# A change to a kernel

A Trainium2 kernel in raw Bass. Each change is traced through the code before it is run; then its result is given, and at the end why.

## The inputs

From the reference program:

~~~python
kernel_name = 'mk_macaron_d1_jaxref_r8_187b8b'
~~~

The reference program's inputs, by name, type and shape:

~~~text
L0_attn_x: float32 [4, 1024, 128]
L0_attn_Wq: float32 [128, 128]
L0_attn_Wk: float32 [128, 128]
L0_attn_Wv: float32 [128, 128]
L0_attn_Wo: float32 [128, 128]
L0_ffn_wqkv: float32 [2, 128, 1536]
L0_ffn_q_scale: float32 [2, 64]
L0_ffn_k_scale: float32 [2, 64]
L0_ffn_wo: float32 [2, 512, 128]
L0_ffn_ln_g: float32 [2, 128]
L0_ffn_ln_b: float32 [2, 128]
L0_ffn_w1: float32 [2, 128, 682]
L0_ffn_b1: float32 [2, 682]
L0_ffn_w2: float32 [2, 341, 128]
L0_ffn_b2: float32 [2, 128]
~~~

## The kernel

This version passes the check below. Parts that the changes do not touch are left out, as marked.

~~~python
from contextlib import ExitStack
import numpy as np
import concourse.bass as bass
from concourse import mybir
F32 = mybir.dt.float32
BF16 = mybir.dt.bfloat16
I32 = mybir.dt.int32
ALU = mybir.AluOpType
ACT = mybir.ActivationFunctionType
AX = mybir.AxisListType.X
P = 128
B, S = 4, 1024
NT = S // P
TOK = B * S
FH, FD = 8, 64
INNER = FH * FD
PAIRS = FH // 2
WIN = 64
UNITS = 2 * PAIRS
DEPTH = 2
HID = 341
CH = 3
CHN = [min(P, HID - P * j) for j in range(CH)]
GH, GD = 16, 8
STACK = 96
LN_EPS = 1e-5
ROOT_BITS = 0x5f3759df
BLOCKS = 8
CW = TOK // BLOCKS
HEADS = B * GH
TURN = 4
CHUNKS = [(i, c) for i in range(NT) for c in range(1 + i // 4)]
VW = GD + 1
class Count:
    def __init__(self, sem, per, by=1, first=1):
        self.sem, self.per, self.by, self.first = sem, per, by, first
    def at(self, layer, n, c):
        return (layer * NT + n) * (self.per * self.by) + (self.first + c * self.by)
def need(eng, count, layer, n, c):
    v = count.at(layer, n, c)
    if not isinstance(v, int) or v > count.first:
        eng.wait_ge(count.sem, v)
def program(nc, x, wqkv, qkscale, wo, w1, w2, cols, rope_cos, rope_sin, bandmask, identb_d, identf_d,
            gw, g_cos, g_sin, causal, stack_tail, out):
    ctx = ExitStack()
    with ctx:
        def sb(name, shape, dt=F32):
            return ctx.enter_context(nc.sbuf_tensor(name, shape, dt))
        def sem(name):
            return ctx.enter_context(nc.semaphore(name))
# ... lines 51 to 93 left out
        ps = [ctx.enter_context(nc.psum_tensor(f"ps{i}", [P, 2, 512], F32)) for i in range(2)]
        psr = ctx.enter_context(nc.psum_tensor("psr", [P, 4, 512], F32))
# ... lines 96 to 101 left out
        parts = [t[:].rearrange("p a u k -> p (a u k)").bitcast(BF16)[:, 0:6 * CW].rearrange("p (a j t) -> p a j t", a=2, j=3)
                 for t in (pr, prT)]
        kst, qst = [t[:].rearrange("p a u k -> p (a u k)").bitcast(BF16).rearrange("p (u t) -> p u t", u=TURN)
                    for t in (pr, prT)]
        v_all = y_att[:].rearrange("p b t -> p (b t)")[:, 4:4 + TOK]
        o_all = y_mid[:].rearrange("p b t -> p (b t)")[:, 4:4 + TOK]
        pT = [t1[:, 0, :], t1[:, 1, 0:896], t2[:, 0, 0:768], t2[:, 1, 0:640],
              qkn[:, 0, 0:512], qkn[:, 0, 512:896], qkn[:, 1, 0:256], qkn[:, 1, 256:384]]
        acc = psr[:, 2:4, :]
        acc_sb = sqk
        causal_s = sb("causal_s", [P, 2, P], BF16)
        vh = sb("vh", [P, 2, NT, VW])
# ... lines 114 to 119 left out
        scratch = nc.dram_tensor("scratch", (2, HEADS, 3, GD, S), BF16, kind="Internal").ap()
# ... lines 121 to 186 left out
        N_MEMSET = 12
# ... lines 188 to 198 left out
        gparts_out = [sem(f"gparts_out{u}") for u in range(2)]
        st_in = [sem(f"st_in{u}") for u in range(TURN)]
        tail_in = sem("tail_in")
        p1_ps = one("p1_ps", len(CHUNKS))
# ... lines 203 to 209 left out
        nT_sb = one("nT_sb", 1)
        nT_in = [sem(f"nT_in{u}") for u in range(TURN)]
        p2_ps = one("p2_ps", NT)
        p2_exp = one("p2_exp", NT)
        vh_done = one("vh_done", 1)
        pv_ps = one("pv_ps", 2)
        acc_done = one("acc_done", 1)
        fin_ps = one("fin_ps", 1)
        osum_done = one("osum_done", 1)
        orec_done = one("orec_done", 1)
# ... lines 220 to 226 left out
        credits = {
# ... lines 228 to 230 left out
            "scalar": [sq_done, qkt_sb, pt_sb, o2_sb, v_sb, exp_done, hq_done, lnv_done, rstd_done,
                       gelu_done, p2_exp, acc_done],
            "tensor": [qk_ps, v_ps, qkt_ps, pt_ps, o2_ps, s_ps, wo_ps, mean_ps, var_ps, g_ps, a_ps, w2_ps,
                       p1_ps, nT_ps, p2_ps, pv_ps, fin_ps],
            "gpsimd": [t2_done, p_norm],
        }
        def steps(eng, step, layer0):
            for lay in range(layer0, layer0 + DEPTH):
                for n in range(2):
                    step((layer0, lay, n))
                with eng.Fori(2, NT - 1) as n:
                    step((layer0, lay, n))
                step((layer0, lay, NT - 1))
            for n in range(2):
                step((layer0, layer0 + DEPTH, n))
        def back(cur, d):
            layer0, lay, n = cur
            if not isinstance(n, int):
                return lay, n - d
            t = (lay - layer0) * NT + n - d
            return (layer0 + t // NT, t % NT) if 0 <= t < DEPTH * NT else None
        def item(cur, s, lag):
            return (back(cur, 0), s - lag) if s >= lag else (back(cur, 1), s - lag + B)
        def head_steps(eng, step):
            for i in range(TURN):
                step(i, i)
            with eng.Fori(1, HEADS // TURN) as g:
                for u in range(TURN):
                    step(g * TURN + u, u)
            for u in range(3):
                step(HEADS + u, u)
        def live(i, back):
            return not isinstance(i, int) or back <= i < HEADS + back
        def ring1(i, u):
            jobs = [("max", i, c) for c in range(len(CHUNKS))] if live(i, 0) else []
            if live(i, 1):
                jobs.insert(8, ("nT", i - 1, 0))
            first = (u + 1) % 2 if not isinstance(i, int) or i else 0
            return [(*job, (first + n) % 2) for n, job in enumerate(jobs)]
        def ring1_free(eng, i, jobs, n):
            if n < 2:
                kind, head, c = "max", i - 1, len(CHUNKS) - 2 + n
                if isinstance(head, int) and head < 0:
                    return
            else:
                kind, head, c, _ = jobs[n - 2]
            need(eng, p1_max if kind == "max" else nT_sb, 0, head, c + 1)
        def ring2(i, u):
            jobs = [("exp", i - 2, kt) for kt in range(NT)] if live(i, 2) else []
            if live(i, 3):
                jobs.insert(4, ("fin", i - 3, 0))
            first = (u + 1) % 2 if not isinstance(i, int) or i > 2 else 0
            return [(*job, (first + n) % 2) for n, job in enumerate(jobs)]
        def ring2_free(eng, i, jobs, n):
            if n < 2:
                kind, head, c = "exp", i - 3, NT - 2 + n
                if isinstance(head, int) and head < 0:
                    return
            else:
                kind, head, c, _ = jobs[n - 2]
            need(eng, p2_exp if kind == "exp" else osum_done, 0, head, c + 1)
        RING = [(s, kind, i) for s in range(B) for kind, i in (("qkt", 0), ("qkt", 1), ("pt", 0), ("pt", 1), ("o2", 0), ("o2", 1))]
        RING_LAG = {"qkt": 1, "pt": 2, "o2": 2}
        RING_FREE = {"qkt": qkt_sb, "pt": pt_sb, "o2": o2_sb}
        def bank_of(s, kind, i):
            return RING.index((s, kind, i)) % 3
        def ring_free(eng, cur, s, kind, i):
            at = RING.index((s, kind, i))
            for places in range(3, 3 * len(RING), 3):
                gone, j = divmod(len(RING) - 1 - at + places, len(RING))
                slot, kind_j, i_j = RING[len(RING) - 1 - j]
                lag = RING_LAG[kind_j]
                tile = back(cur, gone + (slot < lag))
                if tile is not None:
                    need(eng, RING_FREE[kind_j], *tile, 2 * ((slot - lag) % B) + i_j + 1)
                    return
        SHARED = [("v", 0, 0, v_sb), ("g", 0, 2, gelu_done), ("g", 1, 2, gelu_done), ("g", 2, 2, gelu_done),
# ... lines 308 to 311 left out
        def shared_free(eng, cur, name, number=0):
            at = [job[:2] for job in SHARED].index((name, number))
            for places in range(1, 3 * len(SHARED)):
                gone, j = divmod(len(SHARED) - 1 - at + places, len(SHARED))
                _, number_j, d, frees = SHARED[len(SHARED) - 1 - j]
                tile = back(cur, gone + d)
                if tile is not None:
                    need(eng, frees, *tile, number_j + 1)
                    return
        block = ctx.enter_context(nc.Block())
        def turn_at(i, u, per, first):
            if isinstance(i, int):
                return (i // TURN) * per + first
            return (i - u) * (per // TURN) + first
        @block.sync
        def _(sp):
# ... lines 328 to 337 left out
            def load_attention(lay):
                l = lay % DEPTH
                if lay == DEPTH:
                    sp.wait_ge(w_ps, NT)
                need(sp, v_ps, lay, 0, 0)
                need(sp, qk_ps, lay, 0, 0)
                sp.dma_start(wqkv_s[:], wqkv[l]).then_inc(wqkv_in, 16)
                need(sp, tab_scaled, lay, 0, 0)
                sp.dma_start(scl[:], qkscale[l]).then_inc(scl_in, 16)
            def load_wo(lay):
                need(sp, wo_ps, lay, 0, 0)
                sp.dma_start(wo_s[:], wo[lay % DEPTH].rearrange("(j p) n -> p j n", p=P)).then_inc(wo_in, 16)
            def load_mlp(lay):
                l = lay % DEPTH
                need(sp, a_ps, lay, 0, 0)
                sp.dma_start(w1_s[:], w1[l]).then_inc(w1_in, 16)
                need(sp, w2_ps, lay, 0, 0)
                sp.dma_start(w2_s[:, 0:2, :], w2[l, 0:2 * P, :].rearrange("(j p) n -> p j n", p=P)).then_inc(w2_in, 16)
                sp.dma_start(w2_s[0:CHN[2], 2, :], w2[l, 2 * P:HID, :]).then_inc(w2_in, 16)
                need(sp, yo_done, lay, 0, 0)
                sp.dma_start(cols_s[:], cols[l]).then_inc(w2_in, 16)
            def step(cur):
                layer0, lay, n = cur
                if lay > layer0 and lay < layer0 + DEPTH and isinstance(n, int) and n == 0:
                    load_attention(lay)
                for s in range(B):
                    if back(cur, 0) is not None:
                        tile = back(cur, 0)
                        need(sp, v_sb, *tile, s + 1)
                        sp.dma_start(vprev[WIN:P, s, :], vown[0:WIN, s, :]).then_inc(v_hi[s].sem, 16)
                    tile, b = item(cur, s, 2)
                    if tile is not None:
                        need(sp, o2_ps, *tile, 2 * b + 2)
                        sp.dma_start(vprev[0:WIN, b, :], vown[WIN:P, b, :]).then_inc(v_lo[b].sem, 16)
                if lay > layer0 and lay < layer0 + DEPTH and isinstance(n, int) and n < 2:
                    (load_wo, load_mlp)[n](lay)
            sp.wait_ge(memsets, N_MEMSET)
# ... lines 375 to 394 left out
            for u in range(2):
                sp.wait_ge(gparts_out[u], 96 * (B + 1))
            for u in range(TURN):
                sp.dma_start(kst[3 * 3 * GD:STACK, u, :], stack_tail[0]).then_inc(tail_in, 16)
            def load_stacks(i, u):
                need(sp, pv_ps, 0, i - TURN + 1, 0) if live(i, TURN) else None
                src = scratch[0, bass.ds(i, 1), :, :, :].rearrange("o j d t -> (o j d) t").unsqueeze(0)
                sp.dma_start(qst[0:9 * GD, u, :], src.broadcast_to([3, 3 * GD, S])).then_inc(st_in[u], 16)
                sp.dma_start(qst[9 * GD:STACK, u, :], stack_tail[1]).then_inc(st_in[u], 16)
                for j in range(3):
                    sp.dma_start(kst[3 * GD * j:3 * GD * (j + 1), u, :],
                                 scratch[1, bass.ds(i, 1), j, :, :].broadcast_to([3, GD, S])).then_inc(st_in[u], 16)
            def store_max(i, u):
                need(sp, nT_sb, 0, i, 1)
                sp.dma_start(qst[9 * GD:9 * GD + 3, u, :], nT[:, u % 2, :]).then_inc(nT_in[u], 16)
            def head_step(i, u):
                if live(i, 0):
                    load_stacks(i, u)
                if live(i, 2):
                    store_max(i - 2, (u - 2) % TURN)
            for i in range(TURN):
                head_step(i, i)
            with sp.Fori(1, HEADS // TURN) as g:
                for u in range(TURN):
                    head_step(g * TURN + u, u)
            for i in range(HEADS, HEADS + 2):
                head_step(i, i % TURN)
            load_attention(DEPTH)
            load_wo(DEPTH)
# ... lines 424 to 432 left out
        def _(pe):
# ... lines 434 to 444 left out
            def norm(k, src):
                base = 1 + k * BLOCKS
                with pe.Fori(0, BLOCKS // 2) as i:
                    for u in range(2):
                        pe.wait_ge(n_cen, base + 2 * i)
                        pe.matmul(ps_qk[:, u, :], ones[:], src[:, bass.ds((2 * i + u) * CW, CW)],
                                  start=True, stop=True).then_inc(n_mean, 1)
                    for u in range(2):
                        pe.wait_ge(n_sq, k * BLOCKS + 2 * i + u + 1)
                        pe.matmul(ps_s[:, u, :], ones[:], t1[:, u, 0:CW], start=True, stop=True).then_inc(n_var, 1)
            xf = xT[:, :, :].rearrange("p b t -> p (b t)")
            def step(cur):
                tile0, tile1, tile2 = (back(cur, d) for d in range(3))
                def project_v(s):
                    shared_free(pe, cur, "v", s)
                    pe.matmul(psm[:], hs[:, s, :], wqkv_s[:, 2 * INNER:], start=True, stop=True).then_inc(v_ps.sem, 1)
                def project_qk(s):
                    if s == 0:
                        if isinstance(tile0[1], int) and tile0[1] == 0:
                            pe.wait_ge(wqkv_in, 16 * (tile0[0] + 1))
                        need(pe, hs_ready, *tile0, 2)
                    need(pe, qkn_done, *tile0, s)
                    for j in range(2):
                        last = pe.matmul(ps_qk[:, j, :], hs[:, s, :], wqkv_s[:, j * INNER:(j + 1) * INNER],
                                         start=True, stop=True)
                    last.then_inc(qk_ps.sem, 1)
                def turn_qk(s):
                    tile, b = item(cur, s, 1)
                    if tile is None:
                        return
                    need(pe, rot_done, *tile, b + 1)
                    for j in range(2):
                        ring_free(pe, cur, s, "qkt", j)
                        for i in range(PAIRS):
                            last = pe.transpose(psr[:, bank_of(s, "qkt", j), i * P:(i + 1) * P],
                                                t1[:, b % 2, j * INNER + i * P:j * INNER + (i + 1) * P], identf[:])
                        last.then_inc(qkt_ps.sem, 1)
                def scores(s):
# ... lines 483 to 490 left out
                    for j in range(PAIRS):
                        for w in range(2):
                            last = pe.matmul(ps_s[:, j // 2, ((j % 2) * 2 + w) * P:((j % 2) * 2 + w + 1) * P],
                                             qbd[:, b % 2, j, w, :], kT[:, b, j, w * WIN:w * WIN + P],
                                             start=False, stop=(j % 2 == 1 and w == 1), skip_group_check=True)
                    last.then_inc(s_ps.sem, 1)
                def turn_probs(s):
# ... lines 498 to 522 left out
                def gate(j):
                    if tile2 is None:
                        return
                    if j == 0:
                        pe.wait_ge(w1_in, 16 * (tile2[0] + 1))
                        need(pe, hn_done, *tile2, 2)
                    shared_free(pe, cur, "g", j)
                    pe.matmul(psm[0:CHN[j], :], w1_s[:, HID + j * P:HID + j * P + CHN[j]], hn[:],
                              start=True, stop=True).then_inc(g_ps.sem, 1)
                def linear(j):
                    if tile2 is None:
                        return
                    shared_free(pe, cur, "a", j)
                    pe.matmul(psm[0:CHN[j], :], w1_s[:, j * P:j * P + CHN[j]], hn[:],
                              start=True, stop=True).then_inc(a_ps.sem, 1)
                def out_mlp():
                    if tile2 is None:
                        return
                    pe.wait_ge(w2_in, 48 * (tile2[0] + 1))
                    shared_free(pe, cur, "w2")
                    for j in range(CH):
                        last = pe.matmul(psm[:], w2_s[0:CHN[j], j, :], act_t[0:CHN[j], j, :], start=(j == 0), stop=(j == CH - 1))
                    last.then_inc(w2_ps.sem, 1)
                def out_attention():
                    if tile1 is None:
                        return
                    pe.wait_ge(wo_in, 16 * (tile1[0] + 1))
                    need(pe, o2_sb, *tile1, 2 * B)
                    shared_free(pe, cur, "wo")
                    for j in range(PAIRS):
                        last = pe.matmul(psm[:], wo_s[:, j, :], oT[:, j, :, :], start=(j == 0), stop=(j == PAIRS - 1))
                    last.then_inc(wo_ps.sem, 1)
                def mean():
                    if tile1 is None:
                        return
                    need(pe, h1_done, *tile1, 2)
                    shared_free(pe, cur, "mean")
                    pe.matmul(psm[:], ones[:], h1[:], start=True, stop=True).then_inc(mean_ps.sem, 1)
                def variance():
                    if tile1 is None:
                        return
                    need(pe, hq_done, *tile1, 1)
                    shared_free(pe, cur, "var")
                    pe.matmul(psm[:], ones[:], hq[:], start=True, stop=True).then_inc(var_ps.sem, 1)
                for s in range(B):
                    if tile0 is not None:
                        project_qk(s)
                        project_v(s)
                    turn_qk(s)
                    if s == 0:
                        gate(0)
                    if s == 1:
                        linear(0)
                    if s == 2:
                        out_attention()
                    turn_probs(s)
                    if s == 0:
                        gate(1)
                    if s == 1:
                        linear(1)
                    if s == 3:
                        variance()
                    scores(s)
                    if s == 0:
                        gate(2)
                    if s == 1:
                        linear(2)
                    weigh_values(s)
                    if s == 1:
                        out_mlp()
                    if s == 2:
                        mean()
            pe.wait_ge(xt_sb, NT + 2)
            norm(0, xf)
            steps(pe, step, 0)
            need(pe, yo_done, DEPTH, 0, 0)
            norm(1, xf)
            pe.wait_ge(gw_in, 48)
            with pe.Fori(0, B) as b:
                for u in range(2):
                    pe.wait_ge(gz_done, 2 * b + u + 1)
                    pe.wait_ge(grot, 2 * (2 * b + u) + 1)
                    for j in range(2):
                        pe.matmul(ps_qk[:, j, :], gw_s[:, j, :], zs[u], start=True, stop=True)
                    for j in range(2):
                        last = pe.matmul(ps_s[:, j, :], gw_s[:, 2 + j, :], zs[u], start=True, stop=True)
                    last.then_inc(gqk_ps, 1)
                    pe.wait_ge(gv_sb, 2 * b + u + 1)
                    for i in range(4):
                        last = pe.matmul(psr[:, u, i * P:(i + 1) * P], zs[u][:, i * P:(i + 1) * P], gw_s[:, 4, :],
                                         start=True, stop=True)
                    last.then_inc(gv_ps, 1)
            pe.wait_ge(tail_in, 16 * TURN)
            pe.wait_ge(gv_sb, 2 * B + 2)
            pe.wait_ge(grot, 4 * B + 1)
            def max_job(i, u, c, bank):
                t, half = CHUNKS[c]
                lo, hi = half * 512, min((t + 1) * P, (half + 1) * 512)
                diag = hi == (t + 1) * P
                last = pe.matmul(psr[:, bank, 0:hi - lo], qst[0:STACK, u, t * P:(t + 1) * P], kst[0:STACK, u, lo:hi],
                                 start=True, stop=not diag)
                if diag:
                    last = pe.matmul(psr[:, bank, hi - lo - P:hi - lo], identb[:], causal_s[:, 0, :], start=False, stop=True)
                last.then_inc(p1_ps.sem, 1)
            def exp_job(i, u, kt, bank):
                if kt == 0:
                    pe.wait_ge(nT_in[u], turn_at(i, u, 16, 16))
                where = (ps_qk, ps_s)[bank]
                n = S - kt * P
                for lo in range(0, n, 512):
                    hi = min(n, lo + 512)
                    last = pe.matmul(where[:, lo // 512, 0:hi - lo], kst[0:STACK, u, kt * P:(kt + 1) * P],
                                     qst[0:STACK, u, kt * P + lo:kt * P + hi], start=True, stop=lo > 0)
                    if lo == 0:
                        last = pe.matmul(where[:, 0, 0:P], identb[:], causal_s[:, 1, :], start=False, stop=True)
                last.then_inc(p2_ps.sem, 1)
            def products(i, u, part, half):
                if part == 0 and half == 0:
                    need(pe, vh_done, 0, i, 1)
                    pe.wait_ge(zero_done, 1)
                    need(pe, acc_done, 0, i, 0)
                need(pe, p2_exp, 0, i, 4 * part + 4)
                for kt in range(4 * part, 4 * part + 4):
                    lo = max(kt * P, half * 512)
                    c = kt % 4
                    last = pe.matmul(acc[32 * c:32 * c + VW, half, lo - half * 512:512], vh[:, u % 2, kt, :],
                                     pT[kt][:, lo - kt * P:(half + 1) * 512 - kt * P],
                                     start=(part == 0), stop=(part == 1 or half == 0), skip_group_check=True)
                if half == 1:
                    last.then_inc(pv_ps.sem, 1)
            ORDER = "m0 e0 m1 e1 m2 m3 e2 m4 e3 m5 p00 m6 e4 m7 p01 e5 m8 e6 m9 e7 m10 e8 m11 m12 p11".split()
            def head_step(i, u):
                jobs1, jobs2 = ring1(i, u), ring2(i, u)
                if live(i, 0):
                    pe.wait_ge(st_in[u], turn_at(i, u, 80, 80))
                for kind_n in ORDER:
                    n = int(kind_n[1:])
                    if kind_n[0] == "m" and n < len(jobs1):
                        kind, head, c, bank = jobs1[n]
                        ring1_free(pe, i, jobs1, n)
                        if kind == "max":
                            max_job(head, u, c, bank)
                        else:
                            need(pe, n3_done, 0, head, 1)
                            pe.transpose(psr[0:3 * NT, bank, 0:P // 2].bitcast(BF16),
                                         nparts[:, (u - 1) % 2, :, :].rearrange("p j t -> p (j t)"),
                                         identb[:]).then_inc(nT_ps.sem, 1)
                    if kind_n[0] == "e" and n < len(jobs2):
                        kind, head, c, bank = jobs2[n]
                        ring2_free(pe, i, jobs2, n)
                        if kind == "fin":
                            need(pe, acc_done, 0, head, 1)
                            where = (ps_qk, ps_s)[bank]
                            for t in range(NT):
                                last = pe.transpose(where[:, t // 4, (t % 4) * P:(t % 4 + 1) * P],
                                                    acc_sb[:, t * P:(t + 1) * P], identf[:])
                            last.then_inc(fin_ps.sem, 1)
                        else:
                            exp_job(head, (u - 2) % TURN, c, bank)
                    if kind_n[0] == "p" and live(i, 2):
                        products(i - 2, (u - 2) % TURN, n // 10, n % 10)
            head_steps(pe, head_step)
            with pe.Fori(0, NT // 2) as i:
                for u in range(2):
                    pe.wait_ge(w_stage, 2 * i + u + 1)
                    pe.wait_ge(w_tsb, 2 * i + u + 1)
                    for b in range(B):
                        last = pe.transpose(ps_qk[:, u, b * P:(b + 1) * P], t1[:, u, b * P:(b + 1) * P], identf[:])
                    last.then_inc(w_tps, 1)
                    pe.wait_ge(w_tsb, 2 * i + u + 3)
                    pe.wait_ge(w_done, 2 * i + u + 1)
                    pe.matmul(ps_s[:, u, :], gw_s[:, 5, :], t2[:, u, 0:CW], start=True, stop=True).then_inc(w_ps, 1)
            pe.wait_ge(w_done, NT + 2)
            norm(2, xf)
            steps(pe, step, DEPTH)
            with pe.Fori(0, NT // 2) as i:
                for u in range(2):
                    pe.wait_ge(o_stage, 2 * i + u + 1)
                    pe.wait_ge(o_sb, 2 * i + u + 1)
                    for b in range(B):
                        last = pe.transpose(ps_qk[:, u, b * P:(b + 1) * P], prT[:, u, b, :], identf[:])
                    last.then_inc(o_ps, 1)
        @block.vector
        def _(dve):
            for c in credits["vector"]:
                dve.sem_inc(c.sem, 1)
            dve.sem_inc(n_cen, 1)
            dve.sem_inc(n_out, 1)
            for buf in (qbd[:], kT[:], vown[:], vprev[:]):
                dve.memset(buf, 0.0).then_inc(memsets, 1)
            dve.memset(ones[:], 1.0 / P).then_inc(memsets, 1)
            dve.memset(eps[:], LN_EPS).then_inc(memsets, 1)
            for y in (y_in, y_att, y_mid):
                dve.memset(y[:, :, 0:1], 0.0).then_inc(memsets, 1)
            dve.memset(w2_s[:, 2, :], 0.0).then_inc(memsets, 1)
            dve.memset(hs[:], 0.0).then_inc(memsets, 1)
            dve.memset(vh[:, :, :, GD:VW], 1.0).then_inc(memsets, 1)
            dve.wait_ge(memsets, N_MEMSET)
            dve.wait_ge(const_in, 96)
            def norm(k, src, dst, dst_off, dst_row):
                base = 1 + k * BLOCKS
                with dve.Fori(0, BLOCKS // 2) as i:
                    for u in range(2):
                        dve.wait_ge(n_mean, k * BLOCKS + 2 * i + u + 1)
                        dve.wait_ge(n_out, base + 2 * i)
                        dve.tensor_tensor(qkn[:, u, 0:CW], src[:, bass.ds((2 * i + u) * CW, CW)], ps_qk[:, u, :],
                                          ALU.subtract).then_inc(n_cen, 1)
                    for u in range(2):
                        dve.wait_ge(n_rstd, k * BLOCKS + 2 * i + u + 1)
                        dve.wait_ge(n_cen, base + 2 * i + u + 1)
                        dve.tensor_tensor(dst[:, bass.ds(i, 1), 1 + u * CW:1 + (u + 1) * CW].rearrange("p a t -> p (a t)"),
                                          qkn[:, u, 0:CW], t2[:, u, 0:CW], ALU.mult).then_inc(n_out, 1)
            def stage(lay, n):
                y = (y_in, y_mid)[lay % DEPTH]
                dve.wait_ge(v_ps.sem, v_ps.at(lay, n, 0))
                need(dve, qk_ps, lay, n, 0)
                if isinstance(n, int):
                    if lay % DEPTH:
                        need(dve, yo_done, lay - 1, n, 2)
                    else:
                        dve.wait_ge(n_out, 1 + BLOCKS * (2 * (lay // DEPTH) + 1))
                dve.tensor_copy(hs[0:64, :, :], y[0:64, :, bass.ds(n * P + 1, P)]).then_inc(hs_ready.sem, 1)
                dve.tensor_copy(hs[64:P, :, :], y[64:P, :, bass.ds(n * P, P)]).then_inc(hs_ready.sem, 1)
            def scale_tables(lay, n):
                dve.wait_ge(scl_in, 16 * (lay + 1))
                need(dve, t1_done, lay, n, 0)
                need(dve, t2_done, lay, n, 0)
                for i, tab in enumerate((ropec, ropes)):
                    dve.tensor_tensor(rope_n[:, i, :, :], tab[:, bass.ds(n, 1), :, :].rearrange("p o a d -> p (o a) d"),
                                      scl[:, i, :, :], ALU.mult).then_inc(tab_scaled.sem, 1)
            def step(cur):
                ahead, tile0, tile1, tile2 = (back(cur, d) for d in range(-1, 3))
                def sum_reciprocals(s):
                    tile, b = item(cur, s, 2)
                    if tile is None:
                        return
                    need(dve, exp_done, *tile, b + 1)
                    need(dve, p_norm, *tile, b - 1)
                    dve.reciprocal(psum_e[:, b % 2, 1, :], psum_e[:, b % 2, 0, :]).then_inc(rsum_done.sem, 1)
                def carry_keys(s):
                    tile, b = item(cur, s, 1)
                    if tile is None:
                        return
                    need(dve, s_ps, *tile, b - 3)
                    need(dve, qkt_sb, *tile, 2 * (b - B) + 2)
                    dve.tensor_copy(kT[:, b, :, 0:WIN], kT[:, b, :, P:P + WIN]).then_inc(k_carry.sem, 1)
                def squares(s):
                    need(dve, sq_done, *tile0, s + 1)
                    dve.tensor_reduce(ss[:], sqk[:].rearrange("p (h d) -> p h d", d=FD), axis=AX,
                                      op=ALU.add).then_inc(ss_red.sem, 1)
                    need(dve, ss_red, *tile0, s + 1)
                    dve.tensor_scalar(ssc[:], ss[:], 1e-24, None, ALU.max).then_inc(ss_clamp.sem, 1)
                    need(dve, ss_clamp, *tile0, s + 1)
                    dve.tensor_scalar(rn[:, 0, :].bitcast(I32), ssc[:].bitcast(I32), -0.5, float(ROOT_BITS), ALU.mult,
                                      ALU.add).then_inc(rn_guess.sem, 1)
                def newton(s, k):
                    if k == 0:
                        need(dve, rn_guess, *tile0, s + 1)
                    else:
                        need(dve, rn_step, *tile0, 9 * s + 3 * k)
                    dve.tensor_tensor(nw[:, 0, :], rn[:, k, :], rn[:, k, :], ALU.mult).then_inc(rn_step.sem, 1)
# ... lines 784 to 789 left out
                def normalise(s):
                    u = s % 2
                    need(dve, rn_step, *tile0, 9 * s + 9)
                    need(dve, t2_done, *tile0, 2 * s - 2)
                    need(dve, t1_done, *tile0, s - 1)
                    dve.tensor_tensor(qkn[:, u, :].rearrange("p (h d) -> p h d", d=FD),
                                      ps_qk[:].rearrange("p a (h d) -> p (a h) d", d=FD),
                                      rn[:, 3, :].unsqueeze(2).broadcast_to([P, 2 * FH, FD]),
                                      ALU.mult).then_inc(qkn_done.sem, 1)
                def rope_cosines(s):
                    u = s % 2
                    need(dve, qkn_done, *tile0, s + 1)
                    need(dve, tab_scaled, *tile0, 2)
                    need(dve, qkt_ps, *tile0, 2 * (s - 2) + 2)
                    dve.tensor_tensor(t1[:, u, :].rearrange("p (a h d) -> p a h d", a=2, d=FD),
                                      qkn[:, u, :].rearrange("p (a h d) -> p a h d", a=2, d=FD),
                                      rope_n[:, 0, :, :].unsqueeze(2).broadcast_to([P, 2, FH, FD]),
                                      ALU.mult).then_inc(t1_done.sem, 1)
                def rope_sum(s):
                    u = s % 2
                    need(dve, t2_done, *tile0, 2 * s + 2)
                    need(dve, t1_done, *tile0, s + 1)
                    dve.tensor_tensor(t1[:, u, :], t1[:, u, :], t2[:, u, :], ALU.add).then_inc(rot_done.sem, 1)
                def maxima(s):
                    tile, b = item(cur, s, 1)
                    if tile is None:
                        return
                    need(dve, s_ps, *tile, b + 1)
                    need(dve, exp_done, *tile, b - 1)
                    dve.tensor_reduce(nmax[:, b % 2, :], ps_s[:].rearrange("p a (u k) -> p (a u) k", k=P), axis=AX,
                                      op=ALU.max, negate=True).then_inc(max_done.sem, 1)
                def gated(j):
                    if tile2 is None:
                        return
                    need(dve, a_ps, *tile2, j + 1)
                    need(dve, gelu_done, *tile2, j + 1)
                    dve.scalar_tensor_tensor(out=act_t[0:CHN[j], j, :], in0=psm[0:CHN[j], :],
                                             scalar=cols_s[0:CHN[j], j:j + 1], in1=gel[0:CHN[j], j, :],
                                             op0=ALU.add, op1=ALU.mult).then_inc(glu_done.sem, 1)
# ... lines 829 to 858 left out
                def centre():
                    if tile1 is None:
                        return
                    need(dve, mean_ps, *tile1, 1)
                    need(dve, h1_done, *tile1, 2)
                    dve.tensor_tensor(hc[:], h1[:], psm[:], ALU.subtract).then_inc(hc_done.sem, 1)
                def layer_norm():
                    if tile1 is None:
                        return
                    need(dve, rstd_done, *tile1, 1)
                    need(dve, hc_done, *tile1, 1)
                    dve.tensor_tensor(hc[:], hc[:], rstd[:], ALU.mult).then_inc(hn_done.sem, 1)
                    need(dve, hn_done, *tile1, 1)
                    dve.wait_ge(w2_in, 48 * (tile1[0] + 1))
                    dve.tensor_scalar(hn[:], hc[:], cols_s[:, 6:7], cols_s[:, 7:8], ALU.mult,
                                      ALU.add).then_inc(hn_done.sem, 1)
                for s in range(B):
                    sum_reciprocals(s)
                    carry_keys(s)
                    if tile0 is not None:
                        squares(s)
                        newton(s, 0)
                    if s == 0 and tile0 is not None:
                        scale_tables(*tile0)
                    if s == 1:
                        gated(0)
                    if tile0 is not None:
                        newton(s, 1)
                        newton(s, 2)
# ... lines 888 to 890 left out
                    if s == 2:
                        attention_out()
                    if s == 3 and ahead is not None:
                        stage(*ahead)
                    maxima(s)
                    if s == 1:
                        gated(2)
                    if tile0 is not None:
                        rope_cosines(s)
                        rope_sum(s)
# ... lines 901 to 912 left out
            def stage_z(b, u):
                dve.wait_ge(n_out, 1 + 2 * BLOCKS)
                dve.tensor_copy(zs[u].unsqueeze(1), y_in[:, bass.ds(b, 1), 1 + u * CW:1 + (u + 1) * CW]).then_inc(gz_done, 1)
            dve.memset(acc, 0.0).then_inc(zero_done, 1)
            dve.wait_ge(gw_in, 48)
            with dve.Fori(0, B) as b:
# ... lines 919 to 941 left out
            def head_step(i, u):
                if live(i, 2):
                    need(dve, pv_ps, 0, i - 4, 2) if live(i, 4) else None
                    need(dve, vh_done, 0, i - 3, 1) if live(i, 3) else None
                    dve.tensor_scalar(vh[:, u % 2, :, 0:GD], v_all[:, bass.ds((i - 2) * (NT * GD), NT * GD)].rearrange("p (t d) -> p t d", d=GD),
                                      1.0, None, ALU.mult).then_inc(vh_done.sem, 1)
                jobs1 = ring1(i, u)
                if len(jobs1) < 6 and live(i, 1):
                    for k in range(5):
                        split_maxima(i - 1, (u - 1) % 2, k)
                for n, (kind, head, c, bank) in enumerate(jobs1):
                    if kind == "max":
                        t, half = CHUNKS[c]
                        cols_n = min((t + 1) * P, (half + 1) * 512) - half * 512
                        need(dve, p1_ps, 0, head, c + 1)
                        if c == 0 and live(i, 2):
                            need(dve, r1_done, 0, head - 2, 1)
                        dve.tensor_reduce(nm[:, u % 2, half, t:t + 1], psr[:, bank, 0:cols_n], axis=AX, op=ALU.max,
                                          negate=True).then_inc(p1_max.sem, 1)
                        if n < 5 and live(i, 1):
                            split_maxima(i - 1, (u - 1) % 2, n)
                    else:
                        need(dve, nT_ps, 0, head, 1)
                        if live(i, 3):
                            dve.wait_ge(nT_in[(u - 3) % TURN], turn_at(i - 3, (u - 3) % TURN, 16, 16))
                        dve.tensor_copy(nT[:, (u - 1) % 2, :], psr[0:3 * NT, bank, 0:P // 2].bitcast(BF16)).then_inc(nT_sb.sem, 1)
                    if n == 7 and live(i, 3):
                        finish(i - 3, (u - 3) % 2, fin_bank(i, u))
                if len(jobs1) < 6 and live(i, 3):
                    finish(i - 3, (u - 3) % 2, fin_bank(i, u))
            def fin_bank(i, u):
                return [bank for kind, _, _, bank in ring2(i, u) if kind == "fin"][0]
            def split_maxima(head, k, op):
                if op == 0:
                    need(dve, p1_max, 0, head, len(CHUNKS))
                    dve.tensor_tensor(nm[:, k, 0, 4:NT], nm[:, k, 0, 4:NT], nm[:, k, 1, 4:NT], ALU.min).then_inc(nm_done.sem, 1)
                elif op == 1:
                    need(dve, nm_done, 0, head, 1)
                    if live(head, 2):
                        need(dve, nT_ps, 0, head - 1, 0)
                    dve.tensor_copy(nparts[:, k, 0, :], nm[:, k, 0, :]).then_inc(n1_done.sem, 1)
                elif op == 2:
                    need(dve, n1_done, 0, head, 1)
                    dve.tensor_tensor(nres[:, k, :], nm[:, k, 0, :], nparts[:, k, 0, :], ALU.subtract).then_inc(r1_done.sem, 1)
                elif op == 3:
                    need(dve, r1_done, 0, head, 1)
                    dve.tensor_copy(nparts[:, k, 1, :], nres[:, k, :]).then_inc(n2_done.sem, 1)
                else:
                    need(dve, n2_done, 0, head, 1)
                    dve.tensor_tensor(nparts[:, k, 2, :], nres[:, k, :], nparts[:, k, 1, :], ALU.subtract).then_inc(n3_done.sem, 1)
            def finish(head, k, bank):
                where = (ps_qk, ps_s)[bank]
                need(dve, fin_ps, 0, head, 1)
                need(dve, o_done, 0, head, 0)
                dve.tensor_reduce(osum[:, k, :, :],
# ... lines 997 to 1028 left out
        def _(act):
# ... lines 1030 to 1034 left out
            with act.Fori(0, NT // 2) as i:
                for u in range(2):
                    act.wait_ge(xt_ps, 2 * i + u + 3)
                    act.activation(xT[:, :, bass.ds((2 * i + u) * P, P)], ps_qk[:, u, :].rearrange("p (b t) -> p b t", b=B),
                                   ACT.Copy).then_inc(xt_sb, 1)
            def norm(k):
                base = 1 + k * BLOCKS
# ... lines 1042 to 1051 left out
            def step(cur):
                tile0, tile1, tile2 = (back(cur, d) for d in range(3))
                def keep_values(s):
                    if tile0 is None:
                        return
                    need(act, v_ps, *tile0, s + 1)
                    need(act, v_lo[s], *tile0, 1)
                    act.activation(vown[:, s, :], psm[:], ACT.Copy).then_inc(v_sb.sem, 1)
                def keep_outputs(s):
                    tile, b = item(cur, s, 3)
# ... lines 1062 to 1064 left out
                    for h in range(2):
                        bank = psr[:, bank_of((b + 2) % B, "o2", h), :]
                        need(act, o2_ps, *tile, 2 * b + h + 1)
                        for i in range(2):
                            last = act.activation(
                                oT[i * 64:(i + 1) * 64, 2 * h:2 * h + 2, b, :].rearrange("p j (w q) -> p j w q", w=2),
                                bank[i * 64:(i + 1) * 64, :].rearrange("p (j w q) -> p j w q", j=2, w=2)[:, :, :, i * 64:(i + 1) * 64],
                                ACT.Copy)
                        last.then_inc(o2_sb.sem, 1)
                def squares(s):
                    if tile0 is None:
                        return
                    need(act, qk_ps, *tile0, s + 1)
                    need(act, ss_red, *tile0, s)
                    act.activation(sqk[:], ps_qk[:].rearrange("p a c -> p (a c)"), ACT.Square).then_inc(sq_done.sem, 1)
                def keep_qk(s):
                    tile, b = item(cur, s, 1)
                    if tile is None:
                        return
                    need(act, qkt_ps, *tile, 2 * b + 1)
                    need(act, s_ps, *tile, b - 1)
                    for h in range(2):
                        last = act.activation(
                            qbd[h * 64:(h + 1) * 64, b % 2, :, :, h * 64:(h + 1) * 64].rearrange("p j w q -> p (j w) q"),
                            psr[h * 64:(h + 1) * 64, bank_of(s, "qkt", 0), :].rearrange("p (j q) -> p j q", q=64), ACT.Copy)
                    last.then_inc(qkt_sb.sem, 1)
                    need(act, qkt_ps, *tile, 2 * b + 2)
                    need(act, k_carry, *tile, b + 1)
                    act.activation(kT[:, b, :, WIN:WIN + P], psr[:, bank_of(s, "qkt", 1), :].rearrange("p (j t) -> p j t", j=PAIRS),
                                   ACT.Copy).then_inc(qkt_sb.sem, 1)
                def keep_probs(s):
                    tile, b = item(cur, s, 2)
                    if tile is None:
                        return
                    need(act, o2_ps, *tile, 2 * (b - 2) + 2)
                    for h in range(2):
                        need(act, pt_ps, *tile, 2 * b + h + 1)
                        act.activation(prT[:, b % 2, 4 * h:4 * h + 4, :].rearrange("p u q -> p (u q)"),
                                       psr[:, bank_of(s, "pt", h), :], ACT.Copy).then_inc(pt_sb.sem, 1)
                def exponentials(s):
                    tile, b = item(cur, s, 1)
                    if tile is None:
                        return
                    u = b % 2
                    need(act, max_done, *tile, b + 1)
                    need(act, pt_ps, *tile, 2 * (b - 2) + 2)
                    need(act, rsum_done, *tile, b - 1)
                    for j in range(UNITS):
                        last = act.activation(pr[:, u, j, :], ps_s[:, j // 4, (j % 4) * P:(j % 4 + 1) * P], ACT.Exp,
                                              bias=nmax[:, u, j:j + 1], accum_out=psum_e[:, u, 0, j:j + 1])
                    last.then_inc(exp_done.sem, 1)
                def gelu(j):
                    if tile2 is None:
                        return
                    need(act, g_ps, *tile2, j + 1)
                    act.activation(gel[0:CHN[j], j, :], psm[0:CHN[j], :], ACT.Gelu,
                                   bias=cols_s[0:CHN[j], 3 + j:4 + j]).then_inc(gelu_done.sem, 1)
                def square_centred():
                    if tile1 is None:
                        return
                    need(act, hc_done, *tile1, 1)
                    act.activation(hq[:], hc[:], ACT.Square).then_inc(hq_done.sem, 1)
                def deviation():
                    if tile1 is None:
                        return
                    need(act, var_ps, *tile1, 1)
                    act.activation(hq[:], psm[:], ACT.Ln, bias=eps[:]).then_inc(lnv_done.sem, 1)
                    need(act, lnv_done, *tile1, 1)
                    act.activation(rstd[:], hq[:], ACT.Exp, scale=-0.5).then_inc(rstd_done.sem, 1)
                for s in range(B):
                    keep_outputs(s)
                    squares(s)
                    keep_values(s)
                    if s == 3:
                        square_centred()
                    if s == 0:
                        gelu(0)
                    keep_qk(s)
                    keep_probs(s)
                    if s == 0:
                        gelu(1)
                        gelu(2)
                    if s == 3:
                        deviation()
                    exponentials(s)
            norm(0)
            steps(act, step, 0)
            norm(1)
            with act.Fori(0, B) as b:
                for u in range(2):
                    v3 = lambda t: t[:, u, :].rearrange("p (a t) -> p a t", a=2)
                    act.wait_ge(gsum, 2 * b + u + 2)
                    act.activation(parts[u][:, :, 0, :], v3(t1), ACT.Copy).then_inc(gp1, 1)
                    act.wait_ge(gr1, 2 * b + u + 1)
                    act.activation(parts[u][:, :, 1, :], v3(t2), ACT.Copy).then_inc(gp2, 1)
            act.wait_ge(gp3, 2 * B)
            def head_step(i, u):
                for kind, head, c, bank in ring2(i, u):
                    if kind == "fin":
                        continue
                    n = S - c * P
                    need(act, p2_ps, 0, head, c + 1)
                    if live(head, 1):
                        need(act, pv_ps, 0, head - 1, 1 + c // 4)
                    act.activation(pT[c], (ps_qk, ps_s)[bank][:].rearrange("p a q -> p (a q)")[:, 0:n], ACT.Exp,
                                   scale=float(GD) ** -0.5).then_inc(p2_exp.sem, 1)
                if live(i, 2):
                    need(act, pv_ps, 0, i - 2, 2)
                    need(act, fin_ps, 0, i - 2, 0)
                    act.activation(acc_sb[:].rearrange("p (a q) -> p a q", a=2), acc, ACT.Copy).then_inc(acc_done.sem, 1)
            head_steps(act, head_step)
            with act.Fori(0, NT // 2) as i:
                for u in range(2):
                    act.wait_ge(w_tps, 2 * i + u + 3)
                    act.activation(t2[:, u, 0:CW], ps_qk[:, u, :], ACT.Copy).then_inc(w_tsb, 1)
            act.wait_ge(w_done, NT + 2)
            norm(2)
            steps(act, step, DEPTH)
            with act.Fori(0, NT // 2) as i:
                for u in range(2):
                    act.wait_ge(o_ps, 2 * i + u + 3)
                    act.wait_ge(o_out[u], 16 * i + 16)
                    act.activation(pr[:, u, 0:B, :].rearrange("p b t -> p (b t)"), ps_qk[:, u, :], ACT.Copy).then_inc(o_sb, 1)
        @block.gpsimd
        def _(pool):
            for c in credits["gpsimd"]:
                pool.sem_inc(c.sem, 1)
            pool.sem_inc(xt_ps, 2)
            pool.sem_inc(o_ps, 2)
            for c in (gv_ps, gv_sb, w_tps, w_tsb, w_done):
                pool.sem_inc(c, 2)
            for c in (grot, gsum):
                pool.sem_inc(c, 1)
            for u in range(2):
                pool.sem_inc(gparts_out[u], 96)
            for u in range(2):
                pool.sem_inc(o_out[u], 16)
            def step(cur):
                for s in range(B):
                    tile, b = item(cur, s, 2)
                    if tile is not None:
                        need(pool, rsum_done, *tile, b + 1)
                        pool.tensor_tensor(pr[:, b % 2, :, :], pr[:, b % 2, :, :],
                                           psum_e[:, b % 2, 1, :].unsqueeze(2).broadcast_to([P, UNITS, P]),
                                           ALU.mult).then_inc(p_norm.sem, 1)
                    tile = back(cur, 0)
                    if tile is not None:
                        u = s % 2
                        need(pool, qkn_done, *tile, s + 1)
                        need(pool, rot_done, *tile, s - 1)
                        need(pool, tab_scaled, *tile, 2)
                        for a in range(2):
                            src = qkn[:, u, :].rearrange("p (a h d) -> p a h d", a=2, d=FD)[:, :, :, (1 - a) * 32:(2 - a) * 32]
                            dst = t2[:, u, :].rearrange("p (a h d) -> p a h d", a=2, d=FD)[:, :, :, a * 32:(a + 1) * 32]
                            tab = rope_n[:, 1, :, a * 32:(a + 1) * 32].unsqueeze(2).broadcast_to([P, 2, FH, 32])
                            pool.tensor_tensor(dst, src, tab, ALU.mult).then_inc(t2_done.sem, 1)
            steps(pool, step, 0)
            steps(pool, step, DEPTH)
def rope_tables():
    half = np.arange(0, FD, 2, dtype=np.float32)
    inv = (1.0 / 10000.0 ** (half / FD)).astype(np.float32)
    t = np.arange(S, dtype=np.float32)
    freqs = (t[:, None] * inv[None, :]).astype(np.float32)
    base = ((half + 0.4 * FD) / (1.4 * FD)).astype(np.float32)
    power = ((t - S // 2) / float(WIN // 2)).astype(np.float32)
    scale = (base[None, :] ** power[:, None]).astype(np.float32)
    cos, sin = np.cos(freqs), np.sin(freqs)
    both = lambda a, b: np.stack([np.concatenate([a * scale * 8.0, b * scale * 8.0], 1),
                                  np.concatenate([a / scale, b / scale], 1)], 1)
    lay = lambda a: np.ascontiguousarray(a.astype(np.float32).reshape(NT, P, 2, FD).transpose(1, 0, 2, 3))
    return lay(both(cos, cos)), lay(both(-sin, sin))
def global_rope():
    half = GD // 2
    inv = (1.0 / 10000.0 ** (np.arange(half, dtype=np.float32) / half)).astype(np.float32)
    ang = (np.arange(S, dtype=np.float32)[:, None] * inv[None, :]).astype(np.float32)
    cos, sin = np.cos(ang).T, np.sin(ang).T
    tile = lambda a: np.ascontiguousarray(np.tile(a, (GH, 1)).astype(np.float32))
    return tile(np.concatenate([cos, cos])), tile(np.concatenate([-sin, sin]))
def band_mask():
    q = np.arange(P)[:, None, None] % WIN
    w = np.arange(2 * NT)[None, :, None]
    c = np.arange(P)[None, None, :]
    seen = (c >= q) & (c <= q + WIN) & ((w > 0) | (c >= WIN))
    return np.where(seen, 0.0, -1e30).astype(np.float32)
def kernel(L0_attn_x, L0_attn_Wq, L0_attn_Wk, L0_attn_Wv, L0_attn_Wo, L0_ffn_wqkv, L0_ffn_q_scale, L0_ffn_k_scale,
           L0_ffn_wo, L0_ffn_ln_g, L0_ffn_ln_b, L0_ffn_w1, L0_ffn_b1, L0_ffn_w2, L0_ffn_b2):
    import ml_dtypes
    import concourse.bacc as bacc
    from concourse.bass_utils import run_bass_kernel_spmd
    f = lambda a: np.ascontiguousarray(np.asarray(a))
    cols = np.zeros((DEPTH, P, 9), np.float32)
    for j in range(CH):
        cols[:, :CHN[j], j] = f(L0_ffn_b1)[:, j * P:j * P + CHN[j]]
        cols[:, :CHN[j], 3 + j] = f(L0_ffn_b1)[:, HID + j * P:HID + j * P + CHN[j]]
    cols[:, :, 6], cols[:, :, 7], cols[:, :, 8] = f(L0_ffn_ln_g), f(L0_ffn_ln_b), f(L0_ffn_b2)
    qk = np.stack([f(L0_ffn_q_scale), f(L0_ffn_k_scale)], 1)
    swapped = np.concatenate([qk[:, :, FD // 2:], qk[:, :, :FD // 2]], 2)
    qkscale = f(np.broadcast_to(np.stack([qk, swapped], 1)[:, None], (DEPTH, P, 2, 2, FD)))
    rope_cos, rope_sin = rope_tables()
    arrays = {
# ... lines 1265 to 1279 left out
    args = {k: nc.dram_tensor(k, a.shape, mybir.dt.from_np(a.dtype), kind="ExternalInput").ap() for k, a in arrays.items()}
    args["out"] = nc.dram_tensor("out", (B, S, P), F32, kind="ExternalOutput").ap()
# ... lines 1282 to 1285 left out
~~~

## The check

Each version is built for the chip and then run in the instruction-level simulator with its race detector on. The run must end, and the outputs must be finite and agree with the reference within bounds. A version can fail by a data race, a semaphore race, a deadlock, NaN or inf, wrong values, a read of memory that it has not written, or a refusal by the build. The simulator fills memory that was never written with NaN and refuses most reads of bytes that still belong to an earlier tile.

## Change 1, to the kernel above

~~~diff
--- before.py
+++ after.py
@@ -650,12 +650,13 @@
                                      start=(part == 0), stop=(part == 1 or half == 0), skip_group_check=True)
                 if half == 1:
                     last.then_inc(pv_ps.sem, 1)
-            ORDER = "m0 e0 m1 e1 m2 m3 e2 m4 e3 m5 p00 m6 e4 m7 p01 e5 m8 e6 m9 e7 m10 e8 m11 m12 p11".split()
+            ORDER = "m0 e0 m1 m2 e1 p11 m3 e2 m4 e3 m5 m6 e4 m7 p00 m8 e5 m9 p01 e6 m10 e7 m11 e8 m12".split()
+            LAST_ORDER = ["p11", "e0"]
             def head_step(i, u):
                 jobs1, jobs2 = ring1(i, u), ring2(i, u)
                 if live(i, 0):
                     pe.wait_ge(st_in[u], turn_at(i, u, 80, 80))
-                for kind_n in ORDER:
+                for kind_n in ORDER if live(i, 2) else LAST_ORDER if live(i, 3) else ORDER:
                     n = int(kind_n[1:])
                     if kind_n[0] == "m" and n < len(jobs1):
                         kind, head, c, bank = jobs1[n]
@@ -679,8 +680,10 @@
                             last.then_inc(fin_ps.sem, 1)
                         else:
                             exp_job(head, (u - 2) % TURN, c, bank)
-                    if kind_n[0] == "p" and live(i, 2):
-                        products(i - 2, (u - 2) % TURN, n // 10, n % 10)
+                    if kind_n == "p11" and live(i, 3):
+                        products(i - 3, (u - 3) % TURN, 1, 1)
+                    elif kind_n[0] == "p" and n < 10 and live(i, 2):
+                        products(i - 2, (u - 2) % TURN, 0, n)
             head_steps(pe, head_step)
             with pe.Fori(0, NT // 2) as i:
                 for u in range(2):
@@ -1168,10 +1171,14 @@
                         need(act, pv_ps, 0, head - 1, 1 + c // 4)
                     act.activation(pT[c], (ps_qk, ps_s)[bank][:].rearrange("p a q -> p (a q)")[:, 0:n], ACT.Exp,
                                    scale=float(GD) ** -0.5).then_inc(p2_exp.sem, 1)
-                if live(i, 2):
-                    need(act, pv_ps, 0, i - 2, 2)
-                    need(act, fin_ps, 0, i - 2, 0)
-                    act.activation(acc_sb[:].rearrange("p (a q) -> p a q", a=2), acc, ACT.Copy).then_inc(acc_done.sem, 1)
+                    if c == 1 and live(i, 3):
+                        keep_products(i - 3)
+                if live(i, 3) and not live(i, 2):
+                    keep_products(i - 3)
+            def keep_products(head):
+                need(act, pv_ps, 0, head, 2)
+                need(act, fin_ps, 0, head, 0)
+                act.activation(acc_sb[:].rearrange("p (a q) -> p a q", a=2), acc, ACT.Copy).then_inc(acc_done.sem, 1)
             head_steps(act, head_step)
             with act.Fori(0, NT // 2) as i:
                 for u in range(2):
~~~

### Trace

1. Hunks in order.
 - PE `ORDER`: `m2` moves ahead of `e1`; `p11` moves from the end to just after `e1`; `p00` and `p01` move later. `LAST_ORDER = ["p11", "e0"]` is new. Touches psr banks 0-3, ps_qk, ps_s.
 - PE loop header: picks a list by `live(i, 2)`, `live(i, 3)`.
 - PE products: `p11` now serves head i-3; `p00`/`p01` still serve head i-2. Touches acc (psr banks 2, 3), vh, pT, pv_ps.
 - ACT: the acc to acc_sb copy moves from the end of step i (head i-2) to after exp c=1 of step i (head i-3), with a tail call. Touches acc, acc_sb, acc_done.

2. List completeness. CHUNKS has 4·1 + 4·2 = 12 entries, plus one nT, giving m0..m12; ring2 gives 8 exps and one fin, e0..e8. The new ORDER names m0 to m12 and e0 to e8 once each, in rising order, so bank alternation and the `jobs[n - 2]` waits keep their sense. Parsing: `int("00")`=0, `int("01")`=1, `int("11")`=11; `n < 10` admits only the first two to `products(i - 2, ..., 0, n)`.

3. First trips. i=0, 1: both live tests are false, so ORDER runs and no product is issued. i=2: live(2) holds, live(3) does not; `p11` falls to the elif and is stopped by `n < 10`; p00 and p01 run for head 0, pv_ps reaching 1 for that head. ACT at i=2 does eight exps and no copy. i=3: p11 for head 0 raises pv_ps to 2; ACT after c=1 copies head 0, with `need(act, fin_ps, 0, 0, 0)` at the initial credit. Every head still gets exactly two pv_ps increments, p01 then p11, so the Count values mean what they did.

4. Last trips, HEADS = 64. i=64, 65: live(2) holds; p11 serves 61, 62 and p00/p01 serve 62, 63. i=66: live(2) fails, live(3) holds, so LAST_ORDER runs: p11 for 63 with u=(2-3)%4=3, vh half 1, matching 63's parity. `ring2` gives `[].insert(4, fin)`, one job at index 0, so `e0` is the fin. ACT skips fin in its loop, then `if live(i, 3) and not live(i, 2)` copies head 63, raising acc_done, for which e0's `need(pe, acc_done, 0, head, 1)` waits. p11 precedes e0, so this closes; no head is lost or doubled.

5. Could acc be overwritten before it is copied? p00 of head i-2 has `need(pe, acc_done, 0, i, 0)` with i being that head, which means the copy of i-3 is complete. In step i that copy follows p11 of i-3. The acc bank pair is therefore written, read and written again under pv_ps and acc_done. Maximum jobs use psr banks 0 and 1 only, so the copy meets no PE write in its banks.

6. Accumulation. p01 opens bank 3 with start in each of the four quadrants (`32 * c`), and p11 adds with start False one step later. Between them PE writes only psr 0/1, ps_qk and ps_s. The Trainium skill's PSUM page says a first_mm clears the bits of its own bank and quadrants only, so the group stays open soundly across the step boundary.

7. Is pT overwritten before the late p11 reads it? ACT's exp has `need(act, pv_ps, 0, head - 1, 1 + c // 4)`. For head i-2, c=0..3 waits p01 of i-3, done in step i-1; c=4..7 waits p11 of i-3. p11 reads pT[4..7] only and first waits p2_exp(i-3, 8). Ordered both ways.

8. vh. At step i DVE writes the half of head i-2 after `need(dve, pv_ps, 0, i - 4, 2)`, that is p11 in PE step i-1, the same parity. p11 of i-3 in step i reads the other half, which DVE rewrites only in step i+1 after pv_ps(i-3, 2). p11 waits no vh_done itself, but p00 of that head did, earlier on the same engine.

9. Does the new ACT position deadlock? ACT step i: exps 0, 1, copy, exps 2..7. The copy waits p11. PE before p11 has e0, e1 (waiting p2_exp 7 and 8 of head i-3, from ACT's step i-1) and m0..m2 (m2 waits p1_max of m0, which DVE gives). No one of these needs the copy. Then e2 and e3 wait exps 0 and 1; e4, the fin, waits exp 2 and acc_done, both after p11. p00 waits exps 0..3 and acc_done: e0..e3 are already issued, so it is met.

10. DVE side. After maximum 7 `finish(i - 3)` waits fin_ps; PE issues e4 before m7, and e4 needs nothing from DVE beyond `jobs2[2]`'s exp. e6 waits osum_done of the fin; m7 precedes e6, so DVE reaches finish. m10 waits nT_sb, which follows finish and m8; m8 needs n3_done from maxima 0..4. DVE step i's opening wait for p11(i-4) is met in PE step i-1, whose path to p11 needs only DVE step i-1's first maximum. The internals of finish are partly left out and unchanged.

11. SP. `load_stacks(i)` waits pv_ps of head i-4, now raised in PE step i-1 instead of i-2. For i=4: head 0's p11 in PE step 3 lies after e0, which needs nT_in of head 1, stored by SP in step 3 ahead of this wait. In general store_max(i-3) in SP step i-1 precedes. PE step i's st_in wait follows p11 of step i-1, so there is no cycle, only less prefetch time. Head i-4's last readers of kst/qst are its exps in step i-2, earlier than p11, so the wait still covers the overwrite.

12. acc_sb. The copy of i-3 waits `fin_ps, 0, i-3, 0`, the transposes of i-4 in PE step i-1; the fin of i-3 waits acc_done. One buffer suffices.

13. After the loop. pT lies in t1, t2 and qkn. The late p11 of head 63 completes before the copy, the fin and DVE's finish(63), which waits fin_ps; later writes on DVE come behind that, and ACT's t2 writes come after its own copy. The staging lines are left out.

14. Names. `keep_products` sits beside `head_step` in the ACT function and is defined before `head_steps(act, head_step)` calls it. The conditional in the for header is valid Python; symbolic i makes live true, so the Fori body uses ORDER. The copy's operands are unchanged.

15. Weighing. No fault was found. The riskiest access is p11's late accumulation into acc bank 3 ahead of the copy and of the next p00; `need(act, pv_ps, 0, head, 2)` and `need(pe, acc_done, 0, i, 0)` close it. The forecast is that this version passes.

Verdict before the run: it passes the check (chance of passing: 93 in 100).

### Result

The version passed the check.

## Why change 1 passed

A near version deadlocked:

~~~text
DeadlockException: Deadlock detected!
simulate(): machine quiescent with 37 timeline(s) still parked — deadlock:
  core 0 I-13546: parked on SemWait { wait: SyncWait { sync_type: semaphore, id: 207, ant_name: Some("pv_ps"), wait_mode: sem_ge_imm, wait_value: Some(129), wait_reg: None }, receive_overhead_ns: 4 }
  core 0 I-15329: parked on SemWait { wait: SyncWait { sync_type: semaphore, id: 109, ant_name: Some("qkn_done"), wait_mode: sem_ge_imm, wait_value: Some(66), wait_reg: None }, receive_overhead_ns: 8 }
[cut]
~~~

From that version to this one:

~~~diff
--- before.py
+++ after.py
@@ -652,9 +652,10 @@
                     last.then_inc(pv_ps.sem, 1)
             ORDER = "m0 e0 m1 m2 e1 p11 m3 e2 m4 e3 m5 m6 e4 m7 p00 m8 e5 m9 p01 e6 m10 e7 m11 e8 m12".split()
+            LAST_ORDER = ["p11", "e0"]
             def head_step(i, u):
                 jobs1, jobs2 = ring1(i, u), ring2(i, u)
                 if live(i, 0):
                     pe.wait_ge(st_in[u], turn_at(i, u, 80, 80))
-                for kind_n in ORDER:
+                for kind_n in ORDER if live(i, 2) else LAST_ORDER if live(i, 3) else ORDER:
                     n = int(kind_n[1:])
                     if kind_n[0] == "m" and n < len(jobs1):
~~~

It could most easily have broken at the drain step i=66 (HEADS=64). There `ring1` is empty and `ring2` holds only the fin of head 63, which becomes job `e0`. That fin has `need(pe, acc_done, 0, head, 1)`; acc_done comes from `keep_products(63)`, which waits `need(act, pv_ps, 0, head, 2)`; and the second pv_ps increment of head 63 is `p11`, now issued in this same step. In ORDER `e0` stands before `p11`. `LAST_ORDER = ["p11", "e0"]` puts the product first, so the cycle never forms.

The near version used ORDER at every step. PE stopped in `e0` for acc_done, and never reached `p11`. The message fits: pv_ps for head 63, c=2 is 63·2+1+2 = 129, exactly the parked wait, likely ACT's in `keep_products`. The wait on qkn_done 66 is (2·8+0)·4+1+1, layer 2, tile 0, likely Pool ahead in the second pass, a consequence. The rule comes from the code: one engine's queue must not wait on an event that a later instruction of that queue causes. At steps 3 to 65 the fin is `e4`, behind `p11`, so only the last step needs the special list.

On a chip. No chip run of this version is shown, and a pass in the simulator leaves that open.

The trace in hindsight. The forecast was right. Step 4 decided it: it ran i=66, saw that `[].insert(4, fin)` makes the fin `e0`, and noted "p11 precedes e0, so this closes". Steps 9 and 11 cover the steady state: e4 after p11, and the SP wait moved one PE step later. Recounted, one clause is wrong: step 10 lists `jobs2[2]`'s exp as something e4 needs from DVE, but p2_exp is raised by ACT, and so is acc_done, which step 9 names; e4 waits on nothing from DVE directly, so the step's conclusion stands. Steps 10 and 13 touch left-out lines, finish and the staging after the loop, and say so. The pass settles these for the simulator only.

To carry over. When a product is moved to a later pipeline step, run the drain step with its shortened job lists: a job inserted at a fixed index can land at index 0, ahead of the instruction it indirectly waits for on the same engine.
